# A change to a kernel

A Trainium2 kernel in Tile. Each change is traced through the code before it is run; then its result is given, and at the end why.

## The kernel

This version passes the check below.

~~~python
from contextlib import ExitStack
import concourse.bass as bass
import concourse.tile as tile
from concourse import mybir
from concourse.bass import ds, ts
from concourse._compat import with_exitstack
F32 = mybir.dt.float32
I32 = mybir.dt.int32
AF = mybir.ActivationFunctionType
ALU = mybir.AluOpType
PSUM = bass.MemoryType.PSUM
P = 128
D = 64
EPS = 1e-8
CH = 512
S = 32
CD = 2 * CH
LPB = 24
LAND = 12
EVERY = 4
ROW = 4 * 2 * D
U8 = mybir.dt.uint8
EARLY = 4
IDX = 2
XI = 2
@with_exitstack
def din_kernel(
    ctx: ExitStack,
    tc: tile.TileContext,
    r_user: bass.AP,
    r_hist: bass.AP,
    r_item: bass.AP,
    r_cate: bass.AP,
    u_emb: bass.AP,
    i_emb: bass.AP,
    c_emb: bass.AP,
    au_W1: bass.AP,
    au_b1: bass.AP,
    au_alpha: bass.AP,
    au_W2: bass.AP,
    au_b2: bass.AP,
    W1: bass.AP,
    b1: bass.AP,
    alpha1: bass.AP,
    W2: bass.AP,
    b2: bass.AP,
    alpha2: bass.AP,
    W3: bass.AP,
    b3: bass.AP,
    out: bass.AP,
):
    nc = tc.nc
    L, B = r_hist.shape
    NT = B // P
    TD = 2 * CD // P
    ND = NT // TD
    V = i_emb.shape[0]
    A = au_W1.shape[1]
    Z1, Z2, ZO = W1.shape[1], W2.shape[1], W3.shape[1]
    const = ctx.enter_context(tc.tile_pool(name="const", bufs=1))
    small = ctx.enter_context(tc.tile_pool(name="small", bufs=2))
    psum = ctx.enter_context(tc.tile_pool(name="psum", bufs=1, space=PSUM))
    dram = ctx.enter_context(tc.tile_pool(name="dram", bufs=1, space=bass.MemoryType.DRAM))
    def col(v):
        return v.rearrange("(p o) -> p o", o=1)
    def quarter(e, g, n=S):
        return slice((2 * e + g) * S, (2 * e + g) * S + n)
    eps = const.tile([P, 1], F32, name="eps")
    nc.vector.memset(eps, EPS)
    parts = [(0, S), (S, A - S)]
    start = ctx.enter_context(ExitStack())
    pre = start.enter_context(tc.tile_pool(name="pre", bufs=3))
    once = start.enter_context(tc.tile_pool(name="once", bufs=1))
    blk_h = once.tile([P, P], F32, name="blk_h")
    blk_i = once.tile([P, P], F32, name="blk_i")
    blk_m = const.tile([P, P], F32, name="blk_m")
    au_w = once.tile([P, 4, A], F32, name="au_w")
    au_bias = const.tile([P, 1], F32, name="au_bias")
    au_al = const.tile([P, 1], F32, name="au_al")
    au_1al = const.tile([P, 1], F32, name="au_1al")
    au_w2 = const.tile([P, 1], F32, name="au_w2")
    au_bias2 = const.tile([P, 1], F32, name="au_bias2")
    for t in (blk_h, blk_i, blk_m, au_bias, au_al, au_w2):
        nc.vector.memset(t, 0.0)
    nc.sync.dma_start(au_bias2, au_b2.partition_broadcast(P))
    for e in range(2):
        rows = au_W1.rearrange("(g d) a -> d g a", d=D)[e * S : (e + 1) * S]
        for g in range(2):
            r = quarter(e, g)
            nc.sync.dma_start(au_w[r], rows)
            for q, (a0, n) in enumerate(parts):
                c, a = quarter(q, g, n), slice(a0, a0 + n)
                nc.vector.tensor_add(blk_h[r, c], au_w[r, 0, a], au_w[r, 2, a])
                nc.vector.tensor_sub(blk_i[r, c], au_w[r, 1, a], au_w[r, 2, a])
                nc.vector.tensor_copy(blk_m[r, c], au_w[r, 3, a])
    for g in range(2):
        for q, (a0, n) in enumerate(parts):
            r, a = quarter(q, g, n), slice(a0, a0 + n)
            nc.sync.dma_start(au_bias[r], col(au_b1)[a])
            nc.sync.dma_start(au_al[r], col(au_alpha)[a])
            nc.sync.dma_start(au_w2[r], au_W2[a])
    nc.vector.tensor_scalar(au_1al, au_al, -1.0, 1.0, ALU.mult, ALU.add)
    nc.vector.tensor_mul(au_1al, au_1al, au_w2)
    nc.vector.tensor_mul(au_al, au_al, au_w2)
    itT = const.tile([P, ND, CD], F32, name="itT")
    cur = const.tile([P, NT, D], F32, name="cur")
    nc.vector.memset(cur, 0.0)
    land = [const.tile([P, TD, 2 * D], F32, name=f"land{i}") for i in range(EARLY)]
    idx = [const.tile([P, NT], I32, name=f"idx{i}") for i in range(IDX)]
    side = [const.tile([P, 2 * D], F32, name=f"side{i}") for i in range(2)]
    addr = [const.tile([1, ND // EVERY, P], I32, name=f"addr{i}") for i in range(IDX)]
    stats = [const.tile([P, 2 * ND, nc.vector.BN_STATS_DIM], F32, name=f"st{i}") for i in range(2)]
    rstds = [const.tile([P, 1], F32, name=f"rs{i}") for i in range(2)]
    shifts = [const.tile([P, 1], F32, name=f"sh{i}") for i in range(2)]
    px, pz = (psum.tile([P, CD], F32, name=n) for n in ("px", "pz"))
    ph = psum.tile([P, CD], F32, name="ph")
    pg = psum.tile([P, CD], F32, name="pg")
    table = dram.tile([V, 2 * D], F32, name="table")
    xi = dram.tile([ND, P, CD], F32, name="xi")
    ucT = dram.tile([2, ND, P, CD], F32, name="ucT")
    ZA = D
    ZB = Z1 - ZA
    J = P // (2 * ZB)
    w1a = const.tile([P, 4, P], F32, name="w1a")
    w1b = const.tile([P, 4, P + 2 * ZB * (J - 1)], F32, name="w1b")
    za, zb, z2 = (
        [const.tile([n, 1], F32, name=f"{m}{i}") for i in ("b", "al", "1al")]
        for m, n in (("za", P), ("zb", P), ("z2", 2 * Z2))
    )
    bias3 = const.tile([S, ZO], F32, name="bias3")
    mean_of = {
        n: const.tile([n * m, n * m], F32, name=f"mean{n}") for n, m in ((ZA, 2), (ZB, 2 * J), (Z2, 2))
    }
    zstats = [
        const.tile([n, m, nc.vector.BN_STATS_DIM], F32, name=f"zst{i}")
        for i, (n, m) in enumerate(((P, 2 * ND), (P, 2 * ND // J), (2 * Z2, 2 * ND)))
    ]
    zbase = dram.tile([ND + ND // J, P, CD], F32, name="zbase")
    for n, t in mean_of.items():
        m = t.shape[0] // n
        unit = once.tile([n, m, n], F32, name=f"unit{n}")
        nc.vector.memset(unit, 0.0)
        nc.gpsimd.affine_select(
            out=unit, in_=unit, compare_op=ALU.not_equal, fill=1.0, base=0,
            pattern=[[0, m], [-1, n]], channel_multiplier=1,
        )
        unit = unit.rearrange("u m v -> u (m v)")
        nc.tensor.matmul(ph[: n * m, : n * m], unit, unit, start=True, stop=True)
        nc.vector.tensor_scalar_mul(t, ph[: n * m, : n * m], 1.0 / m)
    def load_head_weights():
        for t in (w1a, w1b):
            nc.vector.memset(t, 0.0)
        for g in range(2):
            for e in range(2):
                rows = W1.rearrange("(f d) z -> d f z", d=D)[e * S : (e + 1) * S]
                nc.sync.dma_start(w1a[quarter(e, g), :, ts(g, ZA)], rows[:, :, :ZA])
                z0 = 2 * ZB * (J - 1) + ZB * g
                nc.sync.dma_start(w1b[quarter(e, g), :, z0 : z0 + ZB], rows[:, :, ZA:])
        nc.sync.dma_start(bias3, b3.partition_broadcast(S))
        for i, (v, w) in enumerate(((b1, b2), (alpha1, alpha2))):
            for g in range(2):
                nc.sync.dma_start(za[i][ts(g, ZA)], col(v)[:ZA])
                nc.sync.dma_start(z2[i][ts(g, Z2)], col(w))
            for m in range(2 * J):
                nc.sync.dma_start(zb[i][ts(m, ZB)], col(v)[ZA:])
        for t in (za, zb, z2):
            nc.vector.tensor_scalar(t[2], t[1], -1.0, 1.0, ALU.mult, ALU.add)
    def gather(dst, ids, rows):
        for n in range(ids.shape[1]):
            nc.gpsimd.indirect_dma_start(
                out=dst[:, n, :],
                out_offset=None,
                in_=rows,
                in_offset=bass.IndirectOffsetOnAxis(ap=ids[:, n : n + 1], axis=0),
            )
    def load_ids(t, ids):
        nc.sync.dma_start(t, ids.rearrange("(p n) -> p n", n=NT))
    def load_hist_ids(i, l):
        ids = r_hist[ds(l, 1), :]
        nc.sync.dma_start(idx[i], ids.rearrange("l (p n) -> p (l n)", n=NT))
        with nc.allow_non_contiguous_dma(reason="one index of each partition"):
            nc.sync.dma_start(
                addr[i], ids.rearrange("l (p c n) -> l c n p", p=P, n=EVERY * TD)[:, :, EVERY * TD - 1]
            )
    def to_addresses(i):
        nc.vector.tensor_scalar_mul(addr[i], addr[i], ROW)
    def has_side(k):
        return k % EVERY == EVERY - 1
    def by_tile(t, i):
        return t[:, ts(i, CH)].rearrange("p (n t) -> p n t", t=S)
    def transpose(dst, rows, n=TD):
        for i in range(2):
            for e in range(2):
                nc.vector.transpose(
                    by_tile(dst[ts(e, D)], i)[:, :n], rows[ts(i, D), :n, ts(e, S)]
                )
    def transpose_back(rows, src, n=TD):
        for i in range(2):
            for e in range(2):
                nc.vector.transpose(
                    rows[ts(i, D), :n, ts(e, S)], by_tile(src[ts(e, D)], i)[:, :n]
                )
    def layer(dst, pairs, n=CH, onto=False):
        for i in range(2):
            cols = slice(i * CH, i * CH + n)
            for j, (lhsT, rhs) in enumerate(pairs):
                nc.tensor.matmul(
                    dst[:, cols], lhsT, rhs[:, cols],
                    start=(j == 0 and not onto), stop=(j == len(pairs) - 1),
                    skip_group_check=onto,
                )
    def scale_and_shift(mean, var, n, rstd=None, shift=None):
        std = small.tile([P, 1], F32, tag="std", name="std")
        nc.scalar.activation(std[:n], var, AF.Sqrt, bias=eps[:n])
        if rstd is None:
            rstd = small.tile([P, 1], F32, tag="rstd", name="rstd")
            shift = small.tile([P, 1], F32, tag="shift", name="shift")
        nc.vector.reciprocal(rstd[:n], std[:n])
        nc.vector.scalar_tensor_tensor(shift[:n], mean, -1.0, rstd[:n], ALU.mult, ALU.mult)
        return rstd[:n], shift[:n]
    ids = [once.tile([P, NT], I32, name=f"ids{i}") for i in range(3)]
    for t, v in zip(ids, (r_item, r_user, r_cate)):
        load_ids(t, v)
    load_hist_ids(0, 0)
    per = V // P
    rest = V - P * per
    grid = i_emb[: P * per].rearrange("(p n) d -> p n d", n=per)
    grid_out = table[: P * per].rearrange("(p n) d -> p n d", n=per)
    blocks = [(n0, min(TD, per - n0)) for n0 in range(0, per, TD)]
    if blocks[-1][1] == TD and rest:
        blocks.append((per, 0))
    tabs = {}
    def table_rows(b):
        n0, n = blocks[b]
        tab = pre.tile([P, TD, 2 * D], F32, tag="tab", name="tab")
        m = n
        if n:
            nc.sync.dma_start(tab[:, :n, :D], grid[:, n0 : n0 + n])
        if b == len(blocks) - 1 and rest:
            nc.vector.memset(tab[:, n, :D], 0.0)
            nc.sync.dma_start(tab[:rest, n, :D], i_emb[P * per :])
            m = n + 1
        rT = pre.tile([P, CD], F32, tag="rT", name="rT")
        transpose(rT, tab, m)
        layer((px, pz)[b % 2], [(blk_h, rT)], n=m * S)
        tabs[b] = tab, m
    def table_store(b):
        n0, n = blocks[b]
        tab, m = tabs.pop(b)
        transpose_back(tab[:, :, D:], (px, pz)[b % 2], m)
        if n:
            nc.scalar.dma_start(grid_out[:, n0 : n0 + n], tab[:, :n])
        if m > n:
            nc.scalar.dma_start(table[P * per :], tab[:rest, n])
    def fetch_one(j):
        c, k = j % ND, j // ND
        gather(land[j % EARLY][:, :, :D], ids[k][:, ts(c, TD)], (i_emb, u_emb, c_emb)[k])
    def keep_one(j):
        c, k = j % ND, j // ND
        if k == 0:
            transpose(itT[:, c], land[j % EARLY])
            layer(ph, [(blk_i, itT[:, c])])
            t = pre.tile([P, CD], F32, tag="t", name="t")
            nc.scalar.activation(t, ph, AF.Identity, bias=au_bias)
            nc.scalar.dma_start(xi[c], t)
        else:
            t = pre.tile([P, CD], F32, tag="t", name="t")
            transpose(t, land[j % EARLY])
            nc.scalar.dma_start(ucT[k - 1, c], t)
    with tc.manual_schedule():
        done = 0
        for j in range(3 * ND + 1):
            if j < 3 * ND:
                fetch_one(j)
            while done < len(blocks) + 1 and done < 2 * j + 2 + j // 12:
                if done < len(blocks):
                    table_rows(done)
                if done:
                    table_store(done - 1)
                done += 1
            if j:
                keep_one(j - 1)
        while done < len(blocks) + 1:
            if done < len(blocks):
                table_rows(done)
            table_store(done - 1)
            done += 1
        load_head_weights()
    start.close()
    with ExitStack() as main:
        ring = main.enter_context(tc.tile_pool(name="ring", bufs=1))
        land += [
            ring.tile([P, TD, 2 * D], F32, name=f"land{i}") for i in range(EARLY, LAND)
        ]
        hx = [ring.tile([P, 2, CD], F32, name=f"hx{i}") for i in range(2)]
        xit = [ring.tile([P, CD], F32, name=f"xit{i}") for i in range(XI)]
        zt = ring.tile([P, 2, CD], F32, name="zt")
        for k in range(-10, 0):
            nc.vector.memset(land[k % LAND], 0.0)
        for t in hx:
            nc.vector.memset(t, 0.0)
        layer(px, [(blk_m, hx[0][:, 0])])
        nc.vector.bn_stats(stats[-1 % 2][:, 0, :], hx[0][:, 0, :CH])
        for c in range(1, 2 * ND):
            nc.vector.tensor_copy(stats[-1 % 2][:, c, :], stats[-1 % 2][:, 0, :])
        for i in range(2):
            nc.vector.memset(rstds[i], 0.0)
            nc.vector.memset(shifts[i], 0.0)
        nc.sync.dma_start(xit[-1 % XI], xi[ND - 1])
        flat = table.rearrange("v d -> (v d)").bitcast(U8)
        def rows_by_address(m, part):
            l, c = divmod(m, ND // EVERY)
            dst = side[m % 2].bitcast(U8)
            n = P // EVERY
            _, at = nc.values_load_multi_w_load_instructions(
                addr[l % IDX][:, c, ts(part, n)],
                engines=(mybir.EngineType.Activation,), min_val=0, max_val=ROW * (V - 1),
                skip_runtime_bounds_check_because="the DMA checks the address against the table",
            )
            for j, a in enumerate(at):
                p = part * n + j
                nc.scalar.dma_start(dst[p : p + 1], flat[ds(a, ROW)].rearrange("(o d) -> o d", o=1))
        def by_row(t):
            return t.rearrange("p (n d) -> p n d", d=D)
        def x_of(k):
            return land[k % LAND][:, :, D:]
        def fetch(k):
            l, c = divmod(k, ND)
            n = TD - has_side(k)
            gather(land[k % LAND][:, :n], idx[l % IDX][:, c * TD : c * TD + n], table)
            nc.sync.dma_start(xit[k % XI], xi[c])
        def turn(k):
            rows = land[k % LAND].rearrange("p n (s e c) -> p n s e c", s=2, e=2)
            for i in range(2):
                for e in range(2):
                    dst = hx[k % 2][ts(e, D), :, ts(i, CH)]
                    nc.vector.transpose(
                        dst.rearrange("p s (n t) -> p n s t", t=S), rows[ts(i, D), :, :, e]
                    )
        def product(k):
            hm = hx[k % 2][:, 0]
            nc.vector.tensor_mul(hm, ph, itT[:, k % ND])
            layer(px, [(blk_m, hm)], onto=True)
        def hidden(k):
            l, c = divmod(k, ND)
            nc.vector.tensor_add(x_of(k), by_row(px), by_row(hx[k % 2][:, 1]))
            for i in range(2):
                nc.vector.bn_stats(
                    stats[l % 2][:, 2 * c + i, :], x_of(k)[:, ts(i, TD // 2)]
                )
        def weigh(k):
            nc.vector.tensor_mul(by_row(pg), by_row(pg), x_of(k))
            yT = hx[k % 2][:, 0]
            nc.vector.transpose(yT, pg)
            r = small.tile([P, 2, TD], F32, tag="r", name="r")
            nc.vector.tensor_reduce(
                r, yT.rearrange("p (i n u) -> p i n u", i=2, u=S), mybir.AxisListType.X, ALU.add
            )
            r1 = small.tile([D, 2, TD], F32, tag="r1", name="r1")
            nc.vector.tensor_copy(r1, r[D:])
            w = ph[:, :TD]
            for i in range(2):
                nc.vector.scalar_tensor_tensor(
                    w[ts(i, D)], r[:D, i], au_bias2[:D], r1[:, i], ALU.add, ALU.add
                )
            c = k % ND
            rows = land[k % LAND][:, :, :D]
            nc.vector.tensor_mul(by_row(pg), rows, w.unsqueeze(2).to_broadcast([P, TD, D]))
            nc.vector.tensor_add(cur[:, ts(c, TD)], by_row(pg), cur[:, ts(c, TD)])
        def moments(l):
            i = l % 2
            mv = small.tile([P, 2], F32, tag="mv", name="mv")
            nc.vector.bn_aggr(mv, stats[i].rearrange("p c s -> p (c s)"))
            other = small.tile([P, 2], F32, tag="other", name="other")
            for q in range(2):
                for g in range(2):
                    nc.vector.tensor_copy(other[quarter(q, g)], mv[quarter(q, 1 - g)])
            total = small.tile([P, 2], F32, tag="total", name="total")
            nc.vector.tensor_add(total, mv, other)
            mean = small.tile([P, 1], F32, tag="mean", name="mean")
            nc.vector.tensor_scalar_mul(mean, total[:, 0:1], 0.5)
            dev = small.tile([P, 1], F32, tag="dev", name="dev")
            nc.vector.tensor_sub(dev, mv[:, 0:1], mean)
            half = small.tile([P, 1], F32, tag="half", name="half")
            nc.vector.tensor_scalar_mul(half, total[:, 1:2], 0.5)
            var = small.tile([P, 1], F32, tag="var", name="var")
            nc.vector.scalar_tensor_tensor(var, dev, dev, half, ALU.mult, ALU.add)
            scale_and_shift(mean, var, P, rstds[i], shifts[i])
        def step(k, last=None):
            def has(j):
                return last is None or j <= last
            if has(k):
                fetch(k)
            if has(k - 10):
                i = (k - 10) // ND % 2
                nc.scalar.activation(
                    by_row(pg), x_of(k - 10), AF.Sigmoid, bias=shifts[i], scale=rstds[i]
                )
                nc.scalar.activation(pg, pg, AF.Identity, bias=au_al, scale=au_1al)
            if has(k - 1):
                turn(k - 1)
                nc.scalar.copy(ph, hx[(k - 1) % 2][:, 0])
            if has(k - 2):
                hidden(k - 2)
            if has(k - 1):
                nc.scalar.copy(px, xit[(k - 1) % XI])
                product(k - 1)
            if has(k - 2) and (k - 2) % ND == ND - 1:
                moments((k - 2) // ND)
            if k % ND == 2 and has(k + ND):
                to_addresses((k // ND + 1) % IDX)
            if has(k + EVERY):
                m, part = divmod(k, EVERY)
                rows_by_address(m + 1, part)
            if has(k) and has_side(k):
                nc.scalar.copy(land[k % LAND][:, TD - 1], side[k // EVERY % 2])
            if has(k - 10):
                weigh(k - 10)
        def fetch_ids(k, l0, n):
            l, c = divmod(k, ND)
            if c == 0 and l + 1 < n:
                load_hist_ids((l + 1) % IDX, l0 + l + 1)
        def window(j):
            return slice(2 * ZB * (J - 1 - j), 2 * ZB * (J - 1 - j) + P)
        def base_of_layer1():
            for rest in (False, True):
                for c in range(ND):
                    j = c % J if rest else 0
                    last = not rest or j == J - 1
                    for i in range(2):
                        nc.sync.dma_start(zt[:, i], ucT[i, c])
                    for f, t in ((1, itT[:, c]), (0, zt[:, 0]), (2, zt[:, 1])):
                        w = w1b[:, f, window(j)] if rest else w1a[:, f]
                        for i in range(2):
                            nc.tensor.matmul(
                                pz[:, ts(i, CH)], w, t[:, ts(i, CH)],
                                start=(f == 1 and j == 0), stop=(f == 2 and last),
                            )
                            yield
                    if last:
                        nc.scalar.activation(
                            zt[:, 0], pz, AF.Identity, bias=(zb if rest else za)[0]
                        )
                        nc.sync.dma_start(zbase[ND + c // J if rest else c], zt[:, 0])
                        yield
                        yield
        to_addresses(0)
        for part in range(EVERY):
            rows_by_address(0, part)
        rest_l = L % LPB + LPB
        with tc.For_i(0, L - rest_l, LPB) as l0:
            with tc.manual_schedule():
                for k in range(LPB * ND):
                    fetch_ids(k, l0, LPB + 1)
                    step(k)
        K = rest_l * ND
        def home(i):
            t = land[(K + i // 2) % LAND].rearrange("p (s n) d -> p s (n d)", s=2)
            return t[:, i % 2]
        homes = [0, 1, 2, 3, 6, 7, 8, 9, 4, 5]
        def z_of(c):
            return home(homes[c])
        def rest_of(c):
            return home(homes[ND + c // J])
        def load_base(*cs):
            for c in cs:
                nc.sync.dma_start(z_of(c), zbase[c])
        def row_sums(i, n, m, t):
            for h in range(2):
                nc.vector.bn_stats(zstats[i][:, 2 * m + h, :], t[:n, ts(h, CH)])
        def layer1(c):
            nc.scalar.copy(px, z_of(c))
            if c % J == 0:
                nc.scalar.copy(pz, rest_of(c))
            curT = xit[c % XI]
            transpose(curT, cur[:, ts(c, TD)])
            layer(px, [(w1a[:, 3], curT)], onto=True)
            layer(pz, [(w1b[:, 3, window(c % J)], curT)], onto=True)
        def keep1(c):
            nc.scalar.copy(z_of(c), px)
            row_sums(0, P, c, z_of(c))
            if c % J == J - 1:
                nc.scalar.copy(rest_of(c), pz)
                row_sums(1, P, c // J, rest_of(c))
        def row_factors(i, unit, n):
            mean_mat = mean_of[unit]
            mv = small.tile([P, 2], F32, tag=f"zmv{i}", name="zmv")[:n]
            nc.vector.bn_aggr(mv, zstats[i].rearrange("p c s -> p (c s)"))
            mean = ph[:n, i * 8 : i * 8 + 1]
            nc.tensor.matmul(mean, mean_mat, mv[:, 0:1], start=True, stop=True)
            dev = small.tile([P, 1], F32, tag=f"zdev{i}", name="zdev")[:n]
            nc.vector.tensor_sub(dev, mv[:, 0:1], mean)
            nc.vector.scalar_tensor_tensor(dev, dev, dev, mv[:, 1:2], ALU.mult, ALU.add)
            var = ph[:n, i * 8 + 4 : i * 8 + 5]
            nc.tensor.matmul(var, mean_mat, dev, start=True, stop=True)
            rstd = small.tile([P, 1], F32, tag=f"zrstd{i}", name="zrstd")[:n]
            shift = small.tile([P, 1], F32, tag=f"zshift{i}", name="zshift")[:n]
            return scale_and_shift(mean, var, n, rstd, shift)
        def dice(dst, t, p, factors, consts):
            rstd, shift = factors
            n = t.shape[0]
            nc.scalar.activation(p[:n], t, AF.Sigmoid, bias=shift, scale=rstd)
            nc.vector.tensor_scalar(p[:n], p[:n], consts[2], consts[1], ALU.mult, ALU.add)
            nc.vector.tensor_mul(dst[:n], p[:n], t)
        w2a = zt[:, 1, : 2 * Z2]
        w2b = zt[:, 1, 2 * Z2 : 2 * Z2 * (J + 1)].rearrange("p (j z) -> p j z", j=J)
        w3 = zt[: 2 * Z2, 1, 2 * Z2 * (J + 1) :]
        def load_late_weights():
            nc.vector.memset(zt[:, 1], 0.0)
            for g in range(2):
                nc.sync.dma_start(w2a[ts(g, ZA), ts(g, Z2)], W2[:ZA])
                for j in range(J):
                    nc.sync.dma_start(w2b[ts(2 * j + g, ZB), j, ts(g, Z2)], W2[ZA:])
                o0 = (ND - 1) * 2 * ZO + ZO * g
                nc.sync.dma_start(w3[ts(g, Z2), o0 : o0 + ZO], W3)
        with tc.manual_schedule():
            work = base_of_layer1()
            for k in range(K):
                if k == K - 2 * ND:
                    load_late_weights()
                fetch_ids(k, L - rest_l, rest_l)
                step(k, last=K - 1)
                next(work, None)
            load_base(0, 1)
            for k in range(K, K + 10):
                step(k, last=K - 1)
                if k < K + 4:
                    load_base(*((2, 3), (ND, ND + 1), (4, 5), (6, 7))[k - K])
                c = k - K - 2
                if c >= 1:
                    keep1(c - 1)
                if c >= 0:
                    layer1(c)
            keep1(ND - 1)
            spare = [home(i) for i in range(18, 24)]
            fa, fb = row_factors(0, ZA, P), row_factors(1, ZB, P)
            def activated(c):
                if c % J == 0:
                    dice(rest_of(c), rest_of(c), spare[4 + c // J], fb, zb)
                a = spare[c % 4]
                dice(a, z_of(c), a, fa, za)
                layer(
                    (px, pz, pg, ph)[c % 4][: 2 * Z2], [(w2a, a), (w2b[:, c % J], rest_of(c))]
                )
            def keep2(c):
                t = home(10 + c)[: 2 * Z2]
                nc.scalar.activation(
                    t, (px, pz, pg, ph)[c % 4][: 2 * Z2], AF.Identity, bias=z2[0]
                )
                row_sums(2, 2 * Z2, c, t)
            for c in range(ND + 2):
                if c < ND:
                    activated(c)
                if c >= 2:
                    keep2(c - 2)
            f2 = row_factors(2, Z2, 2 * Z2)
            n = ND * 2 * ZO
            for c in range(ND):
                a = spare[c % 4]
                dice(a, home(10 + c)[: 2 * Z2], a, f2, z2)
                at = (ND - 1 - c) * 2 * ZO
                for i in range(2):
                    nc.tensor.matmul(
                        px[:n, ts(i, CH)], w3[:, at : at + n], a[: 2 * Z2, ts(i, CH)],
                        start=(c == 0), stop=(c == ND - 1),
                    )
            rT, res = spare[4][:S], spare[5][:S]
            nc.vector.transpose(rT, px[:S])
            rT = rT.rearrange("t (i n c g o) -> t i g c n o", i=2, n=TD, c=ND, g=2)
            for i in range(2):
                for g in range(2):
                    nc.vector.tensor_add(
                        res[:, ts(2 * i + g, NT * ZO)].rearrange("t (c n o) -> t c n o", c=ND, n=TD),
                        rT[:, i, g],
                        bias3.unsqueeze(1).unsqueeze(1).to_broadcast([S, ND, TD, ZO]),
                    )
            nc.sync.dma_start(
                out.rearrange("(q t n) o -> t q (n o)", t=S, n=NT),
                res.rearrange("t (q m) -> t q m", q=4),
            )
_INS = ["r_user", "r_hist", "r_item", "r_cate"] + [
    "L0_rec_" + n
    for n in (
        "u_emb i_emb c_emb au_W1 au_b1 au_alpha au_W2 au_b2 W1 b1 alpha1 W2 b2 alpha2 W3 b3".split()
    )
]
def kernel(**inputs):
    import numpy as np
    from concourse import bacc
    from concourse.bass_utils import run_bass_kernel_spmd
    nc = bacc.Bacc("TRN2", target_bir_lowering=False, num_devices=1)
    arrays, args = {}, []
    for name in _INS:
        a = np.ascontiguousarray(inputs[name])
        arrays[f"in_{name}"] = a
        args.append(
            nc.dram_tensor(f"in_{name}", a.shape, mybir.dt.from_np(a.dtype), kind="ExternalInput").ap()
        )
    shape = (inputs["r_user"].shape[0], inputs["L0_rec_W3"].shape[1])
    args.append(nc.dram_tensor("out_0", shape, F32, kind="ExternalOutput").ap())
    with tile.TileContext(nc) as tc:
        din_kernel(tc, *args)
    r = run_bass_kernel_spmd(nc, [arrays], core_ids=[0])
    return r.results[0]["out_0"]
~~~

## The check

Each version is built for the chip and then run in the instruction-level simulator with its race detector on. The run must end, and the outputs must be finite and agree with the reference within bounds. A version can fail by a data race, a semaphore race, a deadlock, NaN or inf, wrong values, a read of memory that it has not written, or a refusal by the build. The simulator fills memory that was never written with NaN and refuses most reads of bytes that still belong to an earlier tile. Tile gives a tile its slot at its first write; tiles of one tag take their slots in the order in which the code first writes them, while other ready work may be reordered; a deadlock over slots is found when the kernel is built.

## Change 1, to the kernel above

~~~diff
--- before.py
+++ after.py
@@ -17,7 +17,8 @@
 CD = 2 * CH
 LPB = 24
 LAND = 12
-EVERY = 4
+SIDES = ((8, 7), (16, 11))
+EARLIER = 0
 ROW = 4 * 2 * D
 U8 = mybir.dt.uint8
 EARLY = 4
@@ -107,8 +108,8 @@
     nc.vector.memset(cur, 0.0)
     land = [const.tile([P, TD, 2 * D], F32, name=f"land{i}") for i in range(EARLY)]
     idx = [const.tile([P, NT], I32, name=f"idx{i}") for i in range(IDX)]
-    side = [const.tile([P, 2 * D], F32, name=f"side{i}") for i in range(2)]
-    addr = [const.tile([1, ND // EVERY, P], I32, name=f"addr{i}") for i in range(IDX)]
+    side = [[const.tile([P, 2 * D], F32, name=f"side{q}{i}") for i in range(2)] for q in range(2)]
+    addr = [[const.tile([1, P], I32, name=f"addr{q}{i}") for i in range(2)] for q in range(2)]
     stats = [const.tile([P, 2 * ND, nc.vector.BN_STATS_DIM], F32, name=f"st{i}") for i in range(2)]
     rstds = [const.tile([P, 1], F32, name=f"rs{i}") for i in range(2)]
     shifts = [const.tile([P, 1], F32, name=f"sh{i}") for i in range(2)]
@@ -131,10 +132,6 @@
     mean_of = {
         n: const.tile([n * m, n * m], F32, name=f"mean{n}") for n, m in ((ZA, 2), (ZB, 2 * J), (Z2, 2))
     }
-    zstats = [
-        const.tile([n, m, nc.vector.BN_STATS_DIM], F32, name=f"zst{i}")
-        for i, (n, m) in enumerate(((P, 2 * ND), (P, 2 * ND // J), (2 * Z2, 2 * ND)))
-    ]
     zbase = dram.tile([ND + ND // J, P, CD], F32, name="zbase")
     for n, t in mean_of.items():
         m = t.shape[0] // n
@@ -176,16 +173,19 @@
     def load_ids(t, ids):
         nc.sync.dma_start(t, ids.rearrange("(p n) -> p n", n=NT))
     def load_hist_ids(i, l):
-        ids = r_hist[ds(l, 1), :]
-        nc.sync.dma_start(idx[i], ids.rearrange("l (p n) -> p (l n)", n=NT))
+        nc.sync.dma_start(idx[i], r_hist[ds(l, 1), :].rearrange("l (p n) -> p (l n)", n=NT))
+    def load_addresses(q, m, l):
+        n = SIDES[q][1] % ND * TD + TD - 1
+        ids = r_hist[ds(l, 1), :].rearrange("l (p n) -> l n p", n=NT)[:, n : n + 1]
         with nc.allow_non_contiguous_dma(reason="one index of each partition"):
-            nc.sync.dma_start(
-                addr[i], ids.rearrange("l (p c n) -> l c n p", p=P, n=EVERY * TD)[:, :, EVERY * TD - 1]
-            )
-    def to_addresses(i):
-        nc.vector.tensor_scalar_mul(addr[i], addr[i], ROW)
-    def has_side(k):
-        return k % EVERY == EVERY - 1
+            nc.sync.dma_start(addr[q][m % 2].unsqueeze(1), ids)
+    def to_addresses(q, m):
+        nc.vector.tensor_scalar_mul(addr[q][m % 2], addr[q][m % 2], ROW)
+    def side_of(k):
+        for q, (every, at) in enumerate(SIDES):
+            if k % every == at:
+                return q, k // every
+        return None
     def by_tile(t, i):
         return t[:, ts(i, CH)].rearrange("p (n t) -> p n t", t=S)
     def transpose(dst, rows, n=TD):
@@ -308,27 +308,27 @@
             nc.vector.memset(shifts[i], 0.0)
         nc.sync.dma_start(xit[-1 % XI], xi[ND - 1])
         flat = table.rearrange("v d -> (v d)").bitcast(U8)
-        def rows_by_address(m, part):
-            l, c = divmod(m, ND // EVERY)
-            dst = side[m % 2].bitcast(U8)
-            n = P // EVERY
+        queues = ((nc.scalar, mybir.EngineType.Activation), (nc.sync, mybir.EngineType.SP))
+        def rows_by_address(q, m, part):
+            dst = side[q][m % 2].bitcast(U8)
+            n = P // SIDES[q][0]
+            engine, kind = queues[q]
             _, at = nc.values_load_multi_w_load_instructions(
-                addr[l % IDX][:, c, ts(part, n)],
-                engines=(mybir.EngineType.Activation,), min_val=0, max_val=ROW * (V - 1),
+                addr[q][m % 2][:, ts(part, n)],
+                engines=(kind,), min_val=0, max_val=ROW * (V - 1),
                 skip_runtime_bounds_check_because="the DMA checks the address against the table",
             )
             for j, a in enumerate(at):
                 p = part * n + j
-                nc.scalar.dma_start(dst[p : p + 1], flat[ds(a, ROW)].rearrange("(o d) -> o d", o=1))
+                engine.dma_start(dst[p : p + 1], flat[ds(a, ROW)].rearrange("(o d) -> o d", o=1))
         def by_row(t):
             return t.rearrange("p (n d) -> p n d", d=D)
         def x_of(k):
             return land[k % LAND][:, :, D:]
         def fetch(k):
             l, c = divmod(k, ND)
-            n = TD - has_side(k)
+            n = TD - (side_of(k) is not None)
             gather(land[k % LAND][:, :n], idx[l % IDX][:, c * TD : c * TD + n], table)
-            nc.sync.dma_start(xit[k % XI], xi[c])
         def turn(k):
             rows = land[k % LAND].rearrange("p n (s e c) -> p n s e c", s=2, e=2)
             for i in range(2):
@@ -407,19 +407,31 @@
                 product(k - 1)
             if has(k - 2) and (k - 2) % ND == ND - 1:
                 moments((k - 2) // ND)
-            if k % ND == 2 and has(k + ND):
-                to_addresses((k // ND + 1) % IDX)
-            if has(k + EVERY):
-                m, part = divmod(k, EVERY)
-                rows_by_address(m + 1, part)
-            if has(k) and has_side(k):
-                nc.scalar.copy(land[k % LAND][:, TD - 1], side[k // EVERY % 2])
+            if has(k):
+                if side_of(k):
+                    q, m = side_of(k)
+                    nc.scalar.copy(land[k % LAND][:, TD - 1], side[q][m % 2])
+                for q in (1, 0):
+                    every, at = SIDES[q]
+                    m, part = divmod(k + every + EARLIER - at, every)
+                    if has(m * every + at):
+                        rows_by_address(q, m, part)
+                nc.sync.dma_start(xit[k % XI], xi[k % ND])
             if has(k - 10):
                 weigh(k - 10)
         def fetch_ids(k, l0, n):
             l, c = divmod(k, ND)
             if c == 0 and l + 1 < n:
                 load_hist_ids((l + 1) % IDX, l0 + l + 1)
+            for q, (every, at) in enumerate(SIDES):
+                for ahead, make in ((6, True), (4, False)):
+                    m, part = divmod(k + every + EARLIER - at + ahead, every)
+                    row = (m * every + at) // ND
+                    if part == 0 and row < n:
+                        if make:
+                            load_addresses(q, m, l0 + row)
+                        else:
+                            to_addresses(q, m)
         def window(j):
             return slice(2 * ZB * (J - 1 - j), 2 * ZB * (J - 1 - j) + P)
         def base_of_layer1():
@@ -444,14 +456,19 @@
                         nc.sync.dma_start(zbase[ND + c // J if rest else c], zt[:, 0])
                         yield
                         yield
-        to_addresses(0)
-        for part in range(EVERY):
-            rows_by_address(0, part)
+        for q, (every, at) in enumerate(SIDES):
+            done = divmod(every + EARLIER - at, every)
+            for m in range(done[0] + 1):
+                load_addresses(q, m, (m * every + at) // ND)
+                to_addresses(q, m)
+            for m in range(done[0] + 1):
+                for part in range(every if m < done[0] else done[1]):
+                    rows_by_address(q, m, part)
         rest_l = L % LPB + LPB
         with tc.For_i(0, L - rest_l, LPB) as l0:
             with tc.manual_schedule():
                 for k in range(LPB * ND):
-                    fetch_ids(k, l0, LPB + 1)
+                    fetch_ids(k, l0, LPB + 4)
                     step(k)
         K = rest_l * ND
         def home(i):
@@ -505,6 +522,11 @@
         w2a = zt[:, 1, : 2 * Z2]
         w2b = zt[:, 1, 2 * Z2 : 2 * Z2 * (J + 1)].rearrange("p (j z) -> p j z", j=J)
         w3 = zt[: 2 * Z2, 1, 2 * Z2 * (J + 1) :]
+        zstats, n = [], 0
+        for rows, m in ((P, 2 * ND), (P, 2 * ND // J), (2 * Z2, 2 * ND)):
+            w = m * nc.vector.BN_STATS_DIM
+            zstats.append(zt[:rows, 0, n : n + w].rearrange("p (c s) -> p c s", c=m))
+            n += w
         def load_late_weights():
             nc.vector.memset(zt[:, 1], 0.0)
             for g in range(2):
~~~

### Trace

**1. The diff, hunk by hunk.**
- Constants: `EVERY = 4` becomes `SIDES = ((8, 7), (16, 11))`, `EARLIER = 0`.
- `side` becomes 2x2 tiles of [P,128]; `addr` becomes 2x2 tiles of [1,P].
- The `zstats` const tiles go.
- `load_hist_ids` loads only `idx`; `load_addresses`, `to_addresses(q, m)` and `side_of` are new.
- `rows_by_address(q, m, part)` uses the ACT queue for q=0 and the SP queue for q=1.
- `fetch` loses the `xit` load, and drops one gather where `side_of(k)` holds.
- `step` copies the side first, then issues the rows, then loads `xit`.
- `fetch_ids` schedules address loads; the prologue is rewritten; the loop passes `LPB + 4`.
- `zstats` becomes slices of `zt[:, 0]`.

**2. Shapes.** `homes` has ten entries for `ND + ND // J`, and `J = P // (2 * ZB)`; ND=8 and J=4 (ZB=16) fit. TD=16, NT=128. The final rearrange of `rT` gives ZO=2. LPB*ND=192 steps per loop trip.

**3. Do the columns match the skipped gather?** Queue 0 takes k=7,15,..., so c=7, column 7*16+15=127; `load_addresses` gives `7 % 8 * 16 + 15`=127. Queue 1 takes k=11,27,..., so c=3, column 63; `11 % 8 * 16 + 15`=63. No k is in both, since 11%8=3. The row is `(m * every + at) // ND`: m for q=0, 2m+1 for q=1; k=27 is l=3 and m=1 gives 3. `side_of` returns a non-empty tuple, which is true even for (0, 0).

**4. Which step writes which part?** For q=0, `divmod(k + 1, 8)`: k=0 gives m=0, part 1; k=6 gives part 7; k=7 copies `side[0][0]` and then begins m=1, part 0, into `side[0][1]`. For q=1, `divmod(k + 5, 16)`: k=0 gives part 5, k=10 part 15, k=11 copies and starts m=1. The prologue has `done`=(0,1) and (0,5), so it issues part 0 of q=0 and parts 0..4 of q=1. All eight parts of 16 rows and sixteen parts of 8 rows are written, covering 128 partitions before each copy.

**5. Are the addresses ready when a register loads them?** For q=0, `ahead` 6 gives `k + 7`: k=1 loads m=1, k=3 multiplies, k=7 first reads. For q=1, `k + 11`: k=5 loads m=1, row 3; k=7 multiplies; k=11 reads. Within one slot, m-2 of q=0 is last read at k=8m-10 and reloaded for m at 8m-7. For q=1 the last read is 16m-22 and the load 16m-11. Each load, multiply and register read stands in that program order on one named tile, from which Tile makes the waits. Multiplying an int32 by 512 through fp32 is exact for an index below 2^22, whose product still fits int32.

**6. The loop's back edge.** At k=185, q=0 loads m=24, row 24; at k=191 part 0 goes out. The next trip starts at m=0, part 1; 24 and 0 share parity. For q=1, k=181 loads m=12, row (192+11)//8=25; parts 0..4 go out at k=187..191, and the next trip begins at part 5. 12 is even too. With `LPB + 4`=28 both rows pass `row < n`. `load_hist_ids` still asks for at most l+1=24, as under 25.

**7. Can row l0+25 leave `r_hist`?** The last l0 is L-rest_l-24, so the row is L-rest_l+1, and `rest_l` is at least 24. It is inside. What range the builder assigns to l0 is not printed.

**8. The tail.** `has(m * every + at)` asks 16m+11 <= 8*rest_l-1, which is 2m+1 < rest_l, the same test as `row < n`; for q=0 both are m < rest_l. No rows are issued from an address that was not loaded. Steps from K on skip the whole block.

**9. Does the later `xit` load race?** Step k reads `xit[(k - 1) % XI]` into `px` and then loads `xit[k % XI]`, the other tile. The reader of that load is step k+1. The previous reader, at step k-1, precedes it. Step 0 reads `xit[1]`, loaded with `xi[ND - 1]` before the loop, and k=191 leaves the same contents there.

**10. SP as an issuing queue, and a possible cycle.** The Trainium skill's DMA page names SP and ACT as the issuers of HWDGE DMAs and says completion is not FIFO per issuer; so the copy needs a completion wait, which Tile supplies on `side[q][m % 2]`. SP meets at step k: id loads, register loads, row DMAs, then `xit`. Each depends only on instructions written earlier (the multiply on Vector, the old copy on ACT). In this manual schedule each of these waits points backwards, so no cycle forms among them. Registers per call are 16 on ACT and 8 on SP, against 32 on ACT earlier.

**11. New operands.** The source is `[:, n : n + 1]` of [1,128,128], so [1,1,128], and `addr.unsqueeze(1)` is [1,1,128]. The strided source stands inside `allow_non_contiguous_dma`. `flat[ds(a, ROW)]` is 512 bytes, matching one `side` row as U8.

**12. Who owns `zt[:, 0]` when the statistics land?** `base_of_layer1` yields 8*8 = 64 times in the first pass and 8*6+2*2 = 52 in the second: 116. K is at least 192, so the generator ends before K, and its last DMA out of `zt[:, 0]` precedes `keep1(0)` at k=K+3. `load_late_weights` touches `zt[:, 1]` only. The slices take 96+24+96=216 floats of 1024. Every group of statistics is written before `bn_aggr`: indices 0..15, 0..3 and 0..15. The third has `2 * Z2` rows, as `row_sums(2, 2 * Z2, ...)` passes.

**13. Names.** The outer `n`, `rows`, `w`, `m`, `done`, `at` are rebound. Nested functions that use these names bind them locally or as parameters, and `n = ND * 2 * ZO` is set later for its own use.

**14. Space, main phase, bytes per partition.** Z2=40 is assumed for the third mean matrix.
- Const: small scalars and `blk_m` 704; `itT`, `cur`, four `land` 98304; `idx` 1024, `side` 2048, `addr` 2048; stats, rstds, shifts 896; `w1a`, `w1b` 5632; biases 320; means 1344. Sum 112320.
- Small: about 1792.
- Ring: eight `land` 65536, `hx` 16384, `xit` 8192, `zt` 8192, so 98304.
- Total 212416. The Trainium skill's SBUF page puts about 208 KiB as usable; about 400 remain. The change adds 1024 for `side` and frees 864. It fits, narrowly.

**15. Weighing.** No fault is found. The riskiest new access is SP's register read of `addr[1][m % 2]` across the back edge, closed by the even trip counts (24 and 12) and by `fetch_ids(k, l0, LPB + 4)`. The residual risks are the thin space margin and the builder's unseen range for l0, both of which would be a refusal by the build. The forecast is a pass.

Verdict before the run: it passes the check (chance of passing: 83 in 100).

### Result

The version passed the check. It also gave the right result on a Trainium2 chip.

## Why change 1 passed

A near version read memory that it had not written, or went out of bounds:

~~~text
RuntimeError: Attempt to read data for sbuf tensor side00_142 (id: 24) accessed memory that's partially uninitialized
~~~

From that version to this one:

~~~diff
--- before.py
+++ after.py
@@ -414,5 +414,5 @@
                 for q in (1, 0):
                     every, at = SIDES[q]
-                    m, part = divmod(k + every + EARLIER - at - 1, every)
+                    m, part = divmod(k + every + EARLIER - at, every)
                     if has(m * every + at):
                         rows_by_address(q, m, part)
@@ -426,5 +426,5 @@
             for q, (every, at) in enumerate(SIDES):
                 for ahead, make in ((6, True), (4, False)):
-                    m, part = divmod(k + every + EARLIER - at - 1 + ahead, every)
+                    m, part = divmod(k + every + EARLIER - at + ahead, every)
                     row = (m * every + at) // ND
                     if part == 0 and row < n:
@@ -458,5 +458,5 @@
                         yield
         for q, (every, at) in enumerate(SIDES):
-            done = divmod(every + EARLIER - at - 1, every)
+            done = divmod(every + EARLIER - at, every)
             for m in range(done[0] + 1):
                 load_addresses(q, m, (m * every + at) // ND)
~~~

The tightest place is each `side` tile: its row DMAs are spread over the steps, and the copy into `land` stands before the row DMAs inside one step. The line that keeps it right is `m, part = divmod(k + every + EARLIER - at, every)`. For q=0 it gives part 1 at k=0 and part 7 at k=6; part 0 comes from the prologue, whose `done` is (0, 1). At k=7, `nc.scalar.copy(land[k % LAND][:, TD - 1], side[q][m % 2])` finds all 128 partitions of `side[0][0]` written.

The near version subtracts 1 more. Then k=0 gives part 0, the prologue issues none, and part 7 (partitions 112 to 127) falls at k=7, after the copy in the same step. The copy reads 16 rows never written, which is the message: `side00` is "partially uninitialized". q=1 would be late in the same way, with part 15 at k=11, but k=7 comes first.

The rule, that a tile that a copy reads whole must be fully written before that read in program order, comes from the code's order and the message. Tile makes waits only for accesses already written, so no wait could supply the late part.

The trace in hindsight. Step 4 decided it: it ran "k=6 gives part 7; k=7 copies" and counted the prologue parts, which is exactly where the near version breaks. Step 15 ranked the back edge as riskiest. Its argument there holds, since 24 and 12 are even, but the near version broke at the copy of `side`, not at the back edge. The byte sum recounts to 212416, about 400 below the about 212,800 usable, but rests on an assumed Z2=40 and on a statistics width of 6 that is not printed; step 12's 216 floats rest on that width too. The pass settles the two doubts left open, the space margin and the builder's range for `l0`, since the version was built.

To carry over. When a tile is filled in parts over several steps and read whole in one of them, run the part index for the step of the read and check whether the last part is issued before or after that read within the step, counting the prologue's parts as well.
